# A change to a kernel

A Trainium2 kernel in raw Bass. Each change is traced through the code before it is run; then its result is given, and at the end why.

## The inputs

From the reference program:

~~~python
kernel_name = 'mk_sandwich_d1_jaxref_r8_e0248d'
_drawn_inputs = setup_inputs
def setup_inputs(seed: int=0):
    np.random.seed(seed)
    _w = jnp.asarray
    def _L0_attn_setup():
        import jax, jax.numpy as jnp
        import numpy as np
        B, T, C = (4, 512, 128)
        key = jax.random.key(seed)
        ks = jax.random.split(key, 6)
        s = 1.0 / np.sqrt(C)
        x = jax.random.normal(ks[0], (B, T, C), dtype=jnp.float32)
        Wi = jax.random.uniform(ks[1], (C, C), jnp.float32, -s, s)
        bi = jax.random.uniform(ks[2], (C,), jnp.float32, -s, s)
        Wr = jax.random.uniform(ks[3], (C, C), jnp.float32, -s, s)
        br = jax.random.uniform(ks[4], (C,), jnp.float32, -s, s)
        cap_lambda = jax.random.uniform(ks[5], (1,), jnp.float32, 0.9, 0.999)
        return {'x': x, 'Wi': Wi, 'bi': bi, 'Wr': Wr, 'br': br, 'cap_lambda': cap_lambda}
    _L0_attn_in = _L0_attn_setup()
    def _L0_ffn_setup():
        import jax, jax.numpy as jnp
        import numpy as np
        E = 32
        K = 4
        H = 128
        I = 96
        ROUTED_SCALING_FACTOR = 1.0
        key = jax.random.key(seed)
        k0, k1, k2, k3, k4, k5 = jax.random.split(key, 6)
        return {'hidden_states': jax.random.normal(k0, (1, 256, H), jnp.float32), 'gate_w': jax.random.normal(k1, (E, H), jnp.float32) * 0.02, 'w1': jax.random.normal(k2, (E, H, I), jnp.float32) * 0.02, 'w3': jax.random.normal(k3, (E, H, I), jnp.float32) * 0.02, 'w2': jax.random.normal(k4, (E, I, H), jnp.float32) * 0.02, 'e_bias': jax.random.normal(k5, (E,), jnp.float32) * 0.02}
    _L0_ffn_in = _L0_ffn_setup()
    _d = {'L0_attn_x': _L0_attn_in['x'], 'L0_attn_Wi': _L0_attn_in['Wi'], 'L0_attn_bi': _L0_attn_in['bi'], 'L0_attn_Wr': _L0_attn_in['Wr'], 'L0_attn_br': _L0_attn_in['br'], 'L0_attn_cap_lambda': _L0_attn_in['cap_lambda'], 'L0_ffn_gate_w': _L0_ffn_in['gate_w'], 'L0_ffn_w1': _L0_ffn_in['w1'], 'L0_ffn_w3': _L0_ffn_in['w3'], 'L0_ffn_w2': _L0_ffn_in['w2'], 'L0_ffn_e_bias': _L0_ffn_in['e_bias']}
    _x0 = _d['L0_attn_x']
    _d['L0_attn_x'] = jax.random.normal(jax.random.fold_in(jax.random.key(seed), 1), (16, 256, 128), dtype=_x0.dtype)
    del _x0
    return _d
def setup_inputs(seed=0):
    import zlib
    import numpy as np
    out = dict(_drawn_inputs(seed))
    spreads = {}
    factors = {'L0_attn_br': 4.451}
    for name, (base, spread) in spreads.items():
        noise = np.random.default_rng([zlib.crc32(name.encode()), seed]).standard_normal(out[name].shape)
        drawn = base * np.exp(spread * noise) if base else spread * noise
        out[name] = jnp.asarray(drawn.astype(out[name].dtype))
    for name, factor in factors.items():
        out[name] = (out[name] * factor).astype(out[name].dtype)
    return out
~~~

## The kernel

This version passes the check below. Parts that the changes do not touch are left out, as marked.

~~~python
from contextlib import ExitStack
import concourse.bass as bass
from concourse import mybir
ALU = mybir.AluOpType
ACT = mybir.ActivationFunctionType
AX_X = mybir.AxisListType.X
F32 = mybir.dt.float32
BF16 = mybir.dt.bfloat16
F16 = mybir.dt.float16
U32 = mybir.dt.uint32
I32 = mybir.dt.int32
P = 128
EPS = 1e-5
K = 4
GT = 4
HALVES = 2
SLOTS = 4
DVE_TABLES = 26
def sandwich_kernel(nc: bass.Bass, x, Wi, bi, Wr, br, cap, gate_w, w1, w3, w2, e_bias, out, xs, ys):
    B, T, C = x.shape
    E, _, I = w1.shape
    TILES = B * T // P
    G = TILES // GT
    GH = G // HALVES
    TH = TILES // HALVES
    GC = GT * P
    SEQ = T
    REGION = TH * P + P
    MAX_BLOCKS = ys[0].shape[0] // P
# ... lines 30 to 32 left out
    with ExitStack() as ctx:
        def sb(name, shape, dt=F32):
            return ctx.enter_context(nc.sbuf_tensor(name, shape, dt))
        def sem(name):
            return ctx.enter_context(nc.semaphore(name))
        bank = [ctx.enter_context(nc.psum_tensor(f"bank{i}", [P, 512], F32)) for i in range(8)]
# ... lines 39 to 52 left out
        before = sb("before", [P, P], BF16)
        ones = sb("ones", [P, P], BF16)
        iota_e, region_e, iota_p = sb("iota_e", [P, E]), sb("region_e", [P, E]), sb("iota_p", [P, 1])
        eps_c = sb("eps_c", [P, 1])
        zeros = sb("zeros", [P, P])
        x_sb = sb("x_sb", [P, TILES, C])
        xn2_all = sb("xn2_all", [P, TILES, C])
# ... lines 60 to 85 left out
        row_of = [sb(f"row_of{h}", [1, P], I32) for h in range(HALVES)]
        tail_of = [sb(f"tail_of{h}", [1, E], I32) for h in range(HALVES)]
        steps_of = [sb(f"steps_of{h}", [1, 1], I32) for h in range(HALVES)]
        xb = sb("xb", [P, SLOTS, C])
# ... lines 90 to 102 left out
        v_var1, a_std1, v_rstd1, v_shift1, a_xn, pe_xnT, a_xnT, pe_z, a_t, a_at, a_at2, a_gate = (sem(n) for n in (
            "v_var1", "a_std1", "v_rstd1", "v_shift1", "a_xn", "pe_xnT", "a_xnT", "pe_z", "a_t", "a_at", "a_at2", "a_gate"))
        v_gated, v_gx, v_scan, pe_h = (sem(n) for n in ("v_gated", "v_gx", "v_scan", "pe_h"))
        v_sth, v_varh, a_stdh, v_rstdh, v_shifth, a_hn, v_x1, v_st2, v_var2, a_std2, v_st1 = (sem(n) for n in (
            "v_sth", "v_varh", "a_stdh", "v_rstdh", "v_shifth", "a_hn", "v_x1", "v_st2", "v_var2", "a_std2", "v_st1"))
        v_rstd2, v_shift2, a_xn2, pe_x2T, a_x2T, a_x2c, pe_logit, a_th = (sem(n) for n in (
            "v_rstd2", "v_shift2", "a_xn2", "pe_x2T", "a_x2T", "a_x2c", "pe_logit", "a_th"))
        v_biased, v_top, v_top_i, v_top_f, v_hot, v_mask, v_add4, v_seen = (sem(n) for n in (
            "v_biased", "v_top", "v_top_i", "v_top_f", "v_hot", "v_mask", "v_add4", "v_seen"))
        v_chosen, v_wsel, v_wscore, v_wsum, v_winv, v_wt = (sem(n) for n in (
            "v_chosen", "v_wsel", "v_wscore", "v_wsum", "v_winv", "v_wt"))
        pe_pos, v_pos, v_picked, v_rowf, v_row = (sem(n) for n in ("pe_pos", "v_pos", "v_picked", "v_rowf", "v_row"))
        l_act, l_tab, l_mix = (sem(n) for n in ("l_act", "l_tab", "l_mix"))
        s_scat = [sem(f"s_scat{h}") for h in range(HALVES)]
        v_pack = sem("v_pack")
        pe_cnt, v_tcol, pe_tab, v_tab = sem("pe_cnt"), sem("v_tcol"), sem("pe_tab"), sem("v_tab")
        s_fill = [sem(f"s_fill{h}") for h in range(HALVES)]
        s_tail = [sem(f"s_tail{h}") for h in range(HALVES)]
        s_xb = [[sem(f"s_xb{h}_{u}") for u in range(SLOTS)] for h in range(HALVES)]
        s_ys = [[sem(f"s_ys{h}_{p}") for p in range(2)] for h in range(HALVES)]
        b_xT, b_xh, b_xl, b_gu, b_tanh, b_silu, b_act, b_ah, b_al, b_aT, b_aTc, b_y, b_yc = (
            [sem(f"{n}{h}") for h in range(HALVES)] for n in (
                "b_xT", "b_xh", "b_xl", "b_gu", "b_tanh", "b_silu", "b_act", "b_ah", "b_al", "b_aT", "b_aTc", "b_y", "b_yc"))
        v_wmax, pe_wmax, v_wrow, pe_wrow, v_wscale, a_wh, v_wl = (sem(n) for n in (
            "v_wmax", "pe_wmax", "v_wrow", "pe_wrow", "v_wscale", "a_wh", "v_wl"))
        s_yk = [sem(f"s_yk{g}") for g in range(G)]
        c_ve, c_std, c_rstd, s_fin, c_fin = (sem(n) for n in ("c_ve", "c_std", "c_rstd", "s_fin", "c_fin"))
        s_out = sem("s_out")
        def ge(eng, s, n):
            if not isinstance(n, int) or n > 0:
                eng.wait_ge(s, n)
        def wait_apart(eng, s, n):
            if not isinstance(n, int):
                eng.to_reg(n)
            eng.wait_ge(s_const, 2)
            eng.wait_ge(s, n)
        def steps_value(eng, h):
            eng.wait_ge(v_tab, h + 1)
            return eng.value_load(steps_of[h][0:1, 0:1], min_val=TH * K // SLOTS - 3, max_val=MAX_BLOCKS // SLOTS - 3)
        def rows_loader(eng, name, n):
            regs = [eng.alloc_register(f"{name}{i}") for i in range(n)]
            def load(table, at, top):
                eng.load(regs, table[0:1, bass.ds(at, n)])
                return [eng.snap(r, min_val=0, max_val=top) for r in regs]
            return load
        def stages(t=6, left=-1):
            return [n <= t and n > left for n in range(7)]
        block = ctx.enter_context(nc.Block())
        @block.sync
        def _(sp):
            sp.dma_start(x_sb[:, 0:GT, :], x_rows[:, 0:GT, :]).then_inc(s_x, 16)
            sp.dma_start(wi_raw[:], Wi).then_inc(s_wmix, 16)
            sp.dma_start(wr_raw[:], Wr).then_inc(s_wmix, 16)
            sp.dma_start(gate_raw[:], gate_w).then_inc(s_wmix, 16)
            with nc.allow_non_contiguous_dma(reason="one bias per channel"):
                sp.dma_start(bias_i[:], bi.rearrange("(p a) -> p a", a=1)).then_inc(s_small, 16)
                sp.dma_start(bias_r[:], br.rearrange("(p a) -> p a", a=1)).then_inc(s_small, 16)
                sp.dma_start(decay[:, 0:1], cap.rearrange("(a b) -> a b", a=1).to_broadcast([P, 1])).then_inc(s_small, 16)
                sp.dma_start(ebias[:], e_bias.rearrange("(a b) -> a b", a=1).to_broadcast([P, E])).then_inc(s_small, 16)
            for g in range(1, G):
                sp.wait_ge(s_x, 16 * g)
                sp.dma_start(x_sb[:, g * GT:(g + 1) * GT, :], x_rows[:, g * GT:(g + 1) * GT, :]).then_inc(s_x, 16)
            sp.wait_ge(s_const, 2)
            for h in range(HALVES):
                sp.dma_start(xs[h][E * REGION:E * REGION + SLOTS * P, :].rearrange("(n p) c -> p n c", p=P),
                             zeros[:].unsqueeze(1).to_broadcast([P, SLOTS, C])).then_inc(s_fill[h], 16)
                sp.dma_start(ys[h].rearrange("(n p) c -> p n c", p=P)[:, TH * K:, :],
                             zeros[:].unsqueeze(1).to_broadcast([P, MAX_BLOCKS - TH * K, C])).then_inc(s_fill[h], 16)
            four = rows_loader(sp, "row", SLOTS)
            def zero_tails(h):
                sp.wait_ge(v_tab, h + 1)
                with sp.Fori(0, E // 4) as e:
                    for r in four(tail_of[h], e * 4, E * REGION - P):
                        sp.dma_start(xs[h][bass.ds(r, P), :], zeros[:]).then_inc(s_tail[h], 16)
            def blocks(h, most_before):
                sp.wait_ge(s_fill[h], 32)
                sp.wait_ge(s_tail[h], 16 * E)
                sp.wait_ge(s_scat[h], 16 * TH * K)
                most = steps_value(sp, h)
                top = (E + 1) * REGION - P
                def load(r, u):
                    sp.dma_start(xb[:, u, :], xs[h][bass.ds(r, P), :]).then_inc(s_xb[h][u], 16)
                def store(q, p):
                    sp.wait_ge(b_yc[h], q * 2 + p + 1)
                    sp.dma_start(ys[h][bass.ds((q * SLOTS + 2 * p) * P, 2 * P), :].rearrange("(b p) c -> p b c", p=P),
                                 yb[:, p, :, :]).then_inc(s_ys[h][p], 16)
                def step(q, stored):
                    rows = four(row_of[h], q * SLOTS + SLOTS, top)
                    for p in range(2):
                        sp.wait_ge(b_xT[h], q * 2 + p + 1)
                        for u in (2 * p, 2 * p + 1):
                            load(rows[u], u)
                        if stored is not None:
                            store(stored, p)
                rows = four(row_of[h], 0, top)
                if h:
                    wait_apart(sp, b_xT[h - 1], most_before * 2 + 6)
                for u in range(SLOTS):
                    load(rows[u], u)
                step(0, None)
                step(1, None)
                with sp.Fori(0, most) as q:
                    step(q + 2, q)
                for q in range(3):
                    for p in range(2):
                        store(most + q, p)
                return most
            zero_tails(0)
            zero_tails(1)
            most_before = None
            for h in range(HALVES):
                most_before = blocks(h, most_before)
            for h in range(HALVES):
                for g in range(h * GH, h * GH + GH):
                    sp.wait_ge(c_fin, g + 1)
                    sp.dma_start(out_rows[:, g * GT:(g + 1) * GT, :], x_sb[:, g * GT:(g + 1) * GT, :]).then_inc(s_out, 16)
            sp.wait_ge(s_out, 16 * G)
        @block.gpsimd
        def _(pool):
            pool.memset(zeros[:], 0.0).then_inc(s_const, 1)
            pool.memset(ident[:], 0.0).then_inc(s_z0, 1)
            pool.memset(before[:], 1.0).then_inc(s_z0, 1)
            pool.memset(ones[:], 1.0)
            pool.memset(eps_c[:], EPS)
            pool.memset(ones_e[:], 1.0)
            pool.memset(seen[:], 0.0)
            pool.memset(ones_row[:], 1.0)
            pool.memset(wmax[:], 0.0)
            pool.iota(iota_e[:], pattern=[[1, E]], base=0, channel_multiplier=0, allow_small_or_imprecise_dtypes=True)
            pool.iota(region_e[:], pattern=[[REGION, E]], base=0, channel_multiplier=0, allow_small_or_imprecise_dtypes=True)
            pool.iota(iota_p[:], pattern=[[0, 1]], base=0, channel_multiplier=1, allow_small_or_imprecise_dtypes=True)
            pool.wait_ge(s_z0, 2)
            pool.affine_select(out=ident[:], in_=ident[:], compare_op=ALU.not_equal, fill=1.0, base=0,
                               pattern=[[-1, P]], channel_multiplier=1)
            pool.affine_select(out=before[:], in_=before[:], compare_op=ALU.is_ge, fill=0.0, base=-1,
                               pattern=[[1, P]], channel_multiplier=-1).then_inc(s_const, 1)
            for h in range(HALVES):
                for g in range(h * GH, h * GH + GH):
                    pool.wait_ge(v_row, g + 1)
                    pool.wait_ge(a_x2c, g + 1)
                    for j in range(GT):
                        for k in range(K):
                            pool.indirect_dma_start(
                                out=xs[h], out_offset=bass.IndirectOffsetOnAxis(
                                    ap=row_xs[:, (g * GT + j) * K + k:(g * GT + j) * K + k + 1], axis=0),
                                in_=xn2_all[:, g * GT + j, :],
                                in_offset=None).then_inc(s_scat[h], 16)
            for h in range(HALVES):
                steps = steps_value(pool, h)
                for p in range(2):
                    wait_apart(pool, s_ys[h][p], steps * 16 + 48)
                pool.wait_ge(v_wl, 1)
                pool.wait_ge(v_pack, (h + 1) * GH)
                for g in range(h * GH, h * GH + GH):
                    for j in range(GT):
                        for k in range(K):
                            pool.indirect_dma_start(
                                out=yk[h][:, g * GT + j - h * TH, k, :], out_offset=None, in_=ys[h],
                                in_offset=bass.IndirectOffsetOnAxis(ap=row_ys[:, (g * GT + j) * K + k:(g * GT + j) * K + k + 1], axis=0),
                            ).then_inc(s_yk[g], 16)
        @block.scalar
        def _(act):
            act.wait_ge(s_small, 64)
            act.wait_ge(s_wmix, 48)
            act.dma_start(w13_raw[:, :, 0, :], w1.rearrange("e h i -> h e i")).then_inc(s_wexp, 16)
            act.dma_start(w13_raw[:, :, 1, :], w3.rearrange("e h i -> h e i")).then_inc(s_wexp, 16)
            act.dma_start(w2_raw, w2.rearrange("e i h -> i e h")).then_inc(s_wexp, 16)
            act.activation(decay[:, 1:2], decay[:, 0:1], ACT.Abs).then_inc(l_act, 1)
            act.wait_ge(l_act, 1)
            act.activation(decay[:, 2:3], decay[:, 1:2], ACT.Exp, scale=-1.0).then_inc(l_act, 1)
            act.wait_ge(l_act, 2)
            act.activation(decay[:, 3:4], decay[:, 2:3], ACT.Ln, bias=1.0).then_inc(s_decay, 1)
            act.mul(bias_i[:], bias_i[:], 0.5)
            act.mul(bias_r[:], bias_r[:], 0.5).then_inc(s_bias, 1)
            act.wait_ge(s_bias, 1)
            act.wait_ge(s_decay, 2)
            act.wait_ge(s_const, 2)
            def norm(out, source, rstd, shift):
                for j in range(GT):
                    ins = act.activation(out[:, j, :], source(j), ACT.Identity, bias=shift[:, j:j + 1], scale=rstd[:, j:j + 1])
                return ins
            def norm_first(g):
                act.wait_ge(v_shift1, g + 1)
                ge(act, pe_xnT, g)
                norm(xn, lambda j: x_sb[:, bass.ds(g * GT + j, 1), :].rearrange("p a c -> p (a c)"),
                     rstd1, shift1).then_inc(a_xn, 1)
            def copy_first(g):
                act.wait_ge(pe_xnT, g + 1)
                ge(act, v_gated, g)
                ge(act, pe_z, g)
                act.copy(xnT[:], ps_xnT[:]).then_inc(a_xnT, 1)
            def gates(g):
                act.wait_ge(pe_z, g + 1)
                act.activation(ti[:], ps_zi[:], ACT.Tanh, bias=bias_i[:], scale=0.5)
                act.activation(tr[:], ps_zr[:], ACT.Tanh, bias=bias_r[:], scale=0.5).then_inc(a_t, 1)
                act.wait_ge(a_t, g + 1)
                ge(act, v_scan, g)
                act.activation(at[:], tr[:], ACT.Exp, bias=decay[:, 5:6], scale=decay[:, 5:6]).then_inc(a_at, 1)
                act.wait_ge(a_at, g + 1)
                act.activation(at2[:], at[:], ACT.Square).then_inc(a_at2, 1)
            def std_first(g):
                act.wait_ge(v_var1, g + 1)
                act.activation(std1[:], mv1[:, :, 1], ACT.Sqrt, bias=eps_c[:]).then_inc(a_std1, 1)
            def root(g):
                act.wait_ge(a_at2, g + 1)
                act.activation(bq[:], at2[:], ACT.Sqrt, bias=decay[:, 4:5], scale=-0.25).then_inc(a_gate, 1)
            def std_mixed(g):
                act.wait_ge(v_varh, g + 1)
                act.activation(stdh[:], mvh[:, :, 1], ACT.Sqrt, bias=eps_c[:]).then_inc(a_stdh, 1)
            def std_second(g):
                act.wait_ge(v_var2, g + 1)
                act.activation(std2[:], mv2[:, :, 1], ACT.Sqrt, bias=eps_c[:]).then_inc(a_std2, 1)
            def norm_mixed(g):
                act.wait_ge(v_shifth, g + 1)
                norm(hn, lambda j: ps_h[:, j * P:(j + 1) * P], rstdh, shifth).then_inc(a_hn, 1)
            def norm_second(g):
                act.wait_ge(v_shift2, g + 1)
                ge(act, pe_x2T, g)
                ge(act, a_x2c, g)
                norm(xn2, lambda j: x_sb[:, bass.ds(g * GT + j, 1), :].rearrange("p a c -> p (a c)"),
                     rstd2, shift2).then_inc(a_xn2, 1)
            def copy_second(g):
                act.wait_ge(pe_x2T, g + 1)
                ge(act, pe_logit, g)
                act.copy(xn2T[:], ps_x2T[:]).then_inc(a_x2T, 1)
            def keep_second(g):
                act.wait_ge(a_xn2, g + 1)
                act.copy(xn2_all[:, bass.ds(g * GT, GT), :], xn2[:]).then_inc(a_x2c, 1)
            def scores(g):
                act.wait_ge(pe_logit, g + 1)
                ge(act, v_chosen, g)
                act.activation(th[:].rearrange("p j e -> p (j e)"), ps_logit[:, 0:GT * E], ACT.Tanh,
                               scale=0.5).then_inc(a_th, 1)
            def step(s, mix, nxt, old, sec, rt):
                if rt:
                    scores(s - 3)
                if mix:
                    gates(s)
                if nxt:
                    std_first(s + 1)
                if mix:
                    root(s)
                if old:
                    std_mixed(s - 1)
                if sec:
                    std_second(s - 2)
                    norm_second(s - 2)
                if old:
                    norm_mixed(s - 1)
                if nxt:
                    norm_first(s + 1)
                if sec:
                    copy_second(s - 2)
                if nxt:
                    copy_first(s + 1)
                if sec:
                    keep_second(s - 2)
# ... lines 360 to 366 left out
            act.activation(w2_h[:], w2_raw, ACT.Identity, scale=wscale[0:I, 1:2]).then_inc(a_wh, 1)
            with act.Fori(4, G - 1) as s:
                step(s, True, True, True, True, True)
            for s in range(G - 1, G + 3):
                step(s, s < G, False, s <= G, s <= G + 1, True)
            for h in range(HALVES):
# ... lines 373 to 395 left out
                for t in range(6):
                    slot(t, t % 2, stages(t))
                with act.Fori(1, most + 1) as q:
                    for p in range(2):
                        slot(q * 2 + 4 + p, p, stages())
# ... lines 401 to 406 left out
        def _(dve):
            def bn(source, st):
                for j in range(GT):
                    ins = dve.bn_stats(st[:, j, :], source(j))
                return ins
            def aggregate(st, mv):
                for j in range(GT):
                    ins = dve.bn_aggr(mv[:, j, :], st[:, j, :])
                return ins
            def x_tile(g):
                return lambda j: x_sb[:, bass.ds(g * GT + j, 1), :].rearrange("p a c -> p (a c)")
            def stats_first(g):
                wait_apart(dve, s_x, 16 * (g + 1))
                bn(x_tile(g), st1).then_inc(v_st1, 1)
            def var_first(g):
                wait_apart(dve, v_st1, g + 1)
                ge(dve, v_shift1, g)
                aggregate(st1, mv1).then_inc(v_var1, 1)
            def rstd(g, a_std, r, std, v_rstd):
                dve.wait_ge(a_std, g + 1)
                dve.reciprocal(r[:], std[:]).then_inc(v_rstd, 1)
            def shift(g, v_rstd, r, mv, out, v_shift):
                dve.wait_ge(v_rstd, g + 1)
                dve.scalar_tensor_tensor(out=out[:], in0=mv[:, :, 0], scalar=-1.0, in1=r[:],
                                         op0=ALU.mult, op1=ALU.mult).then_inc(v_shift, 1)
            def recur(g):
                dve.wait_ge(a_gate, g + 1)
                dve.scalar_tensor_tensor(out=gated[:], in0=ti[:], scalar=1.0, in1=xnT[:],
                                         op0=ALU.add, op1=ALU.mult).then_inc(v_gated, 1)
                dve.wait_ge(v_gated, g + 1)
                dve.tensor_tensor(gx[:], bq[:], gated[:], ALU.mult).then_inc(v_gx, 1)
            def scan(g):
                dve.wait_ge(v_gx, g + 1)
                ge(dve, pe_h, g)
                for t in range(0, GC, SEQ):
                    ins = dve.tensor_tensor_scan(hT[:, t:t + SEQ], at[:, t:t + SEQ], gx[:, t:t + SEQ], 0.0,
                                                 ALU.mult, ALU.add)
                ins.then_inc(v_scan, 1)
            def add_mixed(g):
                dve.wait_ge(a_hn, g + 1)
                dve.tensor_tensor(x_sb[:, bass.ds(g * GT, GT), :], x_sb[:, bass.ds(g * GT, GT), :], hn[:],
                                  ALU.add).then_inc(v_x1, 1)
            def choose(g):
                dve.wait_ge(a_th, g + 1)
                dve.scalar_tensor_tensor(out=biased[:], in0=th[:], scalar=0.5,
                                         in1=ebias_half[:].unsqueeze(1).to_broadcast([P, GT, E]),
                                         op0=ALU.mult, op1=ALU.add).then_inc(v_biased, 1)
            def best(g):
                wait_apart(dve, v_biased, g + 1)
                for j in range(GT):
                    ins = dve.max(top[:, j, :], biased[:, j, :])
                ins.then_inc(v_top, 1)
            def best_experts(g):
                wait_apart(dve, v_top, g + 1)
                for j in range(GT):
                    ins = dve.max_index(top_i[:, j, :], top[:, j, :], biased[:, j, :])
                ins.then_inc(v_top_i, 1)
            def one_hot(g):
                dve.wait_ge(v_top_f, g + 1)
                dve.tensor_tensor(hot_all[:, bass.ds(g * GT, GT), :, :],
                                  iota_e[:].unsqueeze(1).unsqueeze(1).to_broadcast([P, GT, K, E]),
                                  top_f[:].unsqueeze(3).to_broadcast([P, GT, K, E]), ALU.is_equal).then_inc(v_hot, 1)
            def masks(g):
                wait_apart(dve, v_hot, g + 1)
                ge(dve, pe_pos, g)
                with nc.allow_low_precision(reason="a mask of zeros and ones"):
                    dve.tensor_reduce(mask[:], hot_all[:, bass.ds(g * GT, GT), :, :].rearrange("p j k e -> p j e k"),
                                      AX_X, ALU.add).then_inc(v_mask, 1)
            def weights_chosen(g):
                dve.tensor_tensor(chosen[:], hot_all[:, bass.ds(g * GT, GT), :, :],
                                  th[:].unsqueeze(2).to_broadcast([P, GT, K, E]), ALU.mult).then_inc(v_chosen, 1)
            def count(g, reset=0):
                dve.wait_ge(v_mask, g + 1)
                dve.tensor_reduce(add4[:], mask[:].rearrange("p j e -> p e j"), AX_X, ALU.add).then_inc(v_add4, 1)
                dve.wait_ge(v_chosen, g + 1)
                dve.tensor_reduce(wsel[:], chosen[:], AX_X, ALU.add).then_inc(v_wsel, 1)
                dve.wait_ge(pe_pos, g + 1)
                dve.tensor_tensor(pos[:], ps_pos[:, 0:GT * E].rearrange("p (j e) -> p j e", j=GT),
                                  region_e[:].unsqueeze(1).to_broadcast([P, GT, E]), ALU.add).then_inc(v_pos, 1)
                dve.wait_ge(v_add4, g + 1)
                with nc.allow_low_precision(reason="counts of at most 16"):
                    dve.tensor_tensor(seen[:], seen[:], add4[:], ALU.add).then_inc(v_seen, 1)
            def rows(g):
                dve.wait_ge(v_pos, g + 1)
                dve.tensor_tensor(picked[:], hot_all[:, bass.ds(g * GT, GT), :, :],
                                  pos[:].unsqueeze(2).to_broadcast([P, GT, K, E]), ALU.mult).then_inc(v_picked, 1)
                dve.wait_ge(v_wsel, g + 1)
                dve.tensor_scalar(wscore[:], wsel[:], 0.5, 0.5, ALU.mult, ALU.add).then_inc(v_wscore, 1)
                wait_apart(dve, v_picked, g + 1)
                group = row_f[:, bass.ds(g * GT, GT), :]
                dve.tensor_reduce(group, picked[:], AX_X, ALU.add).then_inc(v_rowf, 1)
                dve.wait_ge(v_wscore, g + 1)
                dve.tensor_reduce(wsum[:], wscore[:], AX_X, ALU.add).then_inc(v_wsum, 1)
                dve.wait_ge(v_rowf, g + 1)
                dve.tensor_copy(row_xs[:, bass.ds(g * GT * K, GT * K)].rearrange("p (j k) -> p j k", j=GT),
                                group).then_inc(v_row, 1)
                dve.wait_ge(v_wsum, g + 1)
                dve.reciprocal(winv[:], wsum[:]).then_inc(v_winv, 1)
            def step(s, mix, nxt, old, sec, rt):
                if rt:
                    choose(s - 3)
                if old:
                    wait_apart(dve, pe_h, s)
                    bn(lambda j: ps_h[:, j * P:(j + 1) * P], sth).then_inc(v_sth, 1)
                if rt:
                    best(s - 3)
                if old:
                    wait_apart(dve, v_sth, s)
                    aggregate(sth, mvh).then_inc(v_varh, 1)
                if rt:
                    best_experts(s - 3)
                if nxt:
                    stats_first(s + 1)
                if rt:
                    dve.wait_ge(v_top_i, s - 2)
                    dve.tensor_copy(top_f[:], top_i[:, :, 0:K]).then_inc(v_top_f, 1)
                if nxt:
                    var_first(s + 1)
                if rt:
                    one_hot(s - 3)
                    masks(s - 3)
                    weights_chosen(s - 3)
                    count(s - 3)
                    rows(s - 3)
                if sec:
                    rstd(s - 2, a_std2, rstd2, std2, v_rstd2)
                if rt:
                    dve.wait_ge(v_winv, s - 2)
                    dve.tensor_tensor(wt_all[:, bass.ds((s - 3) * GT, GT), :], wscore[:],
                                      winv[:].unsqueeze(2).to_broadcast([P, GT, K]), ALU.mult).then_inc(v_wt, 1)
                if old:
                    rstd(s - 1, a_stdh, rstdh, stdh, v_rstdh)
                if sec:
                    shift(s - 2, v_rstd2, rstd2, mv2, shift2, v_shift2)
                if nxt:
                    rstd(s + 1, a_std1, rstd1, std1, v_rstd1)
                if old:
                    shift(s - 1, v_rstdh, rstdh, mvh, shifth, v_shifth)
                if nxt:
                    shift(s + 1, v_rstd1, rstd1, mv1, shift1, v_shift1)
                if mix:
                    recur(s)
                if old:
                    add_mixed(s - 1)
                if mix:
                    scan(s)
                if old:
                    wait_apart(dve, v_x1, s)
                    bn(x_tile(s - 1), st2).then_inc(v_st2, 1)
                    wait_apart(dve, v_st2, s)
                    aggregate(st2, mv2).then_inc(v_var2, 1)
            def tables(h):
                n = [h * DVE_TABLES + 1]
                def link(ins):
                    n[0] += 1
                    ins.then_inc(l_tab, 1)
                    dve.wait_ge(l_tab, n[0])
                dve.wait_ge(pe_cnt, h + 1)
                link(dve.tensor_copy(cnt[:], ps_pos[:, 128:128 + E]))
                if h + 1 < HALVES:
                    dve.wait_ge(v_seen, (h + 1) * GH)
                    dve.memset(seen[:], 0.0).then_inc(v_seen, 1)
                link(dve.tensor_scalar(cnt_up[:], cnt[:], float(P - 1), None, ALU.add))
                link(dve.tensor_scalar(nblk_i[:], cnt_up[:], 7, None, ALU.logical_shift_right))
                link(dve.tensor_copy(nblk[:], nblk_i[:]))
                link(dve.tensor_tensor_scan(cum[:], ones_e[:], nblk[:], 0.0, ALU.mult, ALU.add))
                link(dve.tensor_scalar(past[:], cum[:], iota_p[:], None, ALU.is_le))
                link(dve.tensor_tensor(past_n[:], past[:], nblk[:], ALU.mult))
                link(dve.tensor_reduce(tcol[:, 0:1], past[:], AX_X, ALU.add))
                link(dve.tensor_reduce(tcol[:, 1:2], past_n[:], AX_X, ALU.add))
                link(dve.tensor_scalar(tcol[:, 2:3], tcol[:, 0:1], float(E - 1), None, ALU.min))
                link(dve.tensor_tensor(tcol[:, 3:4], iota_p[:], tcol[:, 1:2], ALU.subtract))
                link(dve.tensor_scalar(tcol[:, 4:5], tcol[:, 3:4], float(P), None, ALU.mult))
                link(dve.scalar_tensor_tensor(out=tcol[:, 5:6], in0=tcol[:, 0:1], scalar=float(REGION), in1=tcol[:, 4:5],
                                              op0=ALU.mult, op1=ALU.add))
                dve.tensor_tensor(past_n[:], cnt[:], region_e[:], ALU.add).then_inc(v_tcol, 1)
                link(dve.tensor_scalar(steps_u[:, 0:1], cum[0:1, E - 1:E], -1.0 - 2.0 * SLOTS, None, ALU.add))
                link(dve.tensor_scalar(steps_of[h][:], steps_u[:, 0:1], SLOTS.bit_length() - 1, None, ALU.logical_shift_right))
                dve.wait_ge(v_tcol, h + 1)
                dve.tensor_copy(tail_of[h][:], past_n[0:1, :])
                dve.wait_ge(pe_tab, h + 1)
                link(dve.tensor_copy(expert_of[h][:], ps_setup[0:1, 0:P]))
                dve.tensor_copy(row_of[h][:], ps_setup[0:1, P:2 * P]).then_inc(v_tab, 1)
                link(dve.tensor_tensor(past[:], cum[:], nblk[:], ALU.subtract))
                link(dve.scalar_tensor_tensor(out=pack[:], in0=past[:], scalar=float(P), in1=region_e[:],
                                              op0=ALU.mult, op1=ALU.subtract))
                for g in range(h * GH, (h + 1) * GH):
                    link(dve.tensor_tensor(picked[:], hot_all[:, g * GT:(g + 1) * GT, :, :],
                                           pack[:].unsqueeze(1).unsqueeze(1).to_broadcast([P, GT, K, E]), ALU.mult))
                    link(dve.tensor_reduce(wsel[:], picked[:], AX_X, ALU.add))
                    dve.tensor_tensor(row_ys[:, g * GT * K:(g + 1) * GT * K].rearrange("p (j k) -> p j k", j=GT),
                                      row_f[:, g * GT:(g + 1) * GT, :], wsel[:], ALU.add).then_inc(v_pack, 1)
                assert n[0] == (h + 1) * DVE_TABLES + 1
            def weights_max():
                dve.wait_ge(s_wexp, 48)
                dve.tensor_reduce(wmax[:, 0:1], w13_raw.rearrange("c e w i -> c (e w i)"), AX_X, ALU.max, apply_absolute_value=True)
                dve.tensor_reduce(wmax[0:I, 1:2], w2_raw.rearrange("i e c -> i (e c)"), AX_X, ALU.max,
                                  apply_absolute_value=True).then_inc(v_wmax, 1)
            def weights_scale():
                n = [0]
                def link(ins):
                    n[0] += 1
                    ins.then_inc(v_wrow, 1)
                    dve.wait_ge(v_wrow, n[0])
# ... lines 611 to 621 left out
            def weights_rest():
                dve.wait_ge(v_wscale, 1)
                for part, (lo, hi, raw) in enumerate(((w13_l[:], w13_h[:], w13_raw), (w2_l[:], w2_h[:], w2_raw))):
                    dve.wait_ge(a_wh, part + 1)
                    rows = raw.shape[0]
                    ins = dve.scalar_tensor_tensor(out=lo, in0=raw, scalar=wscale[0:rows, part:part + 1], in1=hi,
                                                   op0=ALU.mult, op1=ALU.subtract)
                ins.then_inc(v_wl, 1)
            stats_first(0)
            var_first(0)
            dve.wait_ge(s_small, 64)
            dve.memset(decay[:, 4:5], 0.25)
# ... lines 634 to 652 left out
            weights_scale()
            with dve.Fori(4, GH + 3) as s:
                step(s, True, True, True, True, True)
            weights_rest()
# ... lines 657 to 660 left out
            for h in range(HALVES):
# ... lines 662 to 688 left out
                for t in range(6):
                    slot(t, t // 2 - 2, t % 2, stages(t))
                with dve.Fori(1, most + 1) as q:
                    for p in range(2):
                        slot(q * 2 + 4 + p, q, p, stages())
# ... lines 694 to 698 left out
                def link(ins):
                    n[0] += 1
                    ins.then_inc(l_mix, 1)
                    wait_apart(dve, l_mix, n[0])
# ... lines 703 to 708 left out
                        y = yk[h][:, t - h * TH, k, :]
                        if k == 0:
                            ins = dve.tensor_scalar(mix[:, b, j, :], y, wt_all[:, t, 0:1], None, ALU.mult)
                        else:
                            ins = dve.scalar_tensor_tensor(out=mix[:, b, j, :], in0=y, scalar=wt_all[:, t, k:k + 1],
                                                           in1=mix[:, b, j, :], op0=ALU.mult, op1=ALU.add)
                    link(ins)
                link(bn(lambda j: mix[:, b, j, :], st3))
                aggregate(st3, mv3[:, b, :, :]).then_inc(c_ve, 1)
                assert n[0] == (g + 1) * (K + 1)
            def finish(g):
                b = g % 2
                dve.wait_ge(c_std, g + 1)
                dve.reciprocal(rstd3[:, b, :], std3[:, b, :]).then_inc(c_rstd, 1)
                dve.wait_ge(c_rstd, g + 1)
                for j in range(GT):
                    dve.tensor_scalar(mix[:, b, j, :], mix[:, b, j, :], mv3[:, b, j, 0:1], rstd3[:, b, j:j + 1],
                                      ALU.subtract, ALU.mult).then_inc(s_fin, 1)
                dve.wait_ge(s_fin, GT * (g + 1))
                dve.tensor_tensor(x_sb[:, g * GT:(g + 1) * GT, :], mix[:, b, :, :], x_sb[:, g * GT:(g + 1) * GT, :],
                                  ALU.add).then_inc(c_fin, 1)
            dve.tensor_scalar(wt_all[:], wt_all[:], wscale[:, 3:4], None, ALU.mult).then_inc(v_wt, 1)
            dve.wait_ge(v_wt, G + 1)
            for g in range(G):
                combine(g, g // GH)
                if g:
                    finish(g - 1)
            finish(G - 1)
        @block.tensor
        def _(pe):
            pe.wait_ge(s_const, 2)
            pe.wait_ge(s_wmix, 48)
            pe.transpose(ps_setup[:, 0:P], wi_raw[:], ident[:])
            pe.transpose(ps_setup[:, P:2 * P], wr_raw[:], ident[:])
            pe.transpose(ps_setup[:, 2 * P:2 * P + E], gate_raw[:], ident[0:E, 0:E]).then_inc(s_setT, 1)
            def turn_first(g):
                pe.wait_ge(a_xn, g + 1)
                ge(pe, a_xnT, g)
                for j in range(GT):
                    ins = pe.transpose(ps_xnT[:, j * P:(j + 1) * P], xn[:, j, :], ident[:])
                ins.then_inc(pe_xnT, 1)
            def mixer(g):
                pe.wait_ge(a_xnT, g + 1)
                pe.matmul(ps_zi[:], wiT[:], xnT[:], start=True, stop=True)
                pe.matmul(ps_zr[:], wrT[:], xnT[:], start=True, stop=True).then_inc(pe_z, 1)
            def mixed(g):
                pe.wait_ge(v_scan, g + 1)
                for j in range(GT):
                    ins = pe.transpose(ps_h[:, j * P:(j + 1) * P], hT[:, j * P:(j + 1) * P], ident[:])
                ins.then_inc(pe_h, 1)
            def turn_second(g):
                pe.wait_ge(a_xn2, g + 1)
                ge(pe, a_x2T, g)
                for j in range(GT):
                    ins = pe.transpose(ps_x2T[:, j * P:(j + 1) * P], xn2[:, j, :], ident[:])
                ins.then_inc(pe_x2T, 1)
            def router(g):
                pe.wait_ge(a_x2T, g + 1)
                ge(pe, a_th, g)
                for j in range(GT):
                    ins = pe.matmul(ps_logit[:, j * E:(j + 1) * E], xn2T[:, j * P:(j + 1) * P], gateT[:],
                                    start=True, stop=True)
                ins.then_inc(pe_logit, 1)
            def positions(g, reset):
                pe.wait_ge(v_mask, g + 1)
                ge(pe, v_seen, g + reset)
                for j in range(GT):
                    dst = ps_pos[:, j * E:(j + 1) * E]
                    pe.matmul(dst, ones[:], seen[:], start=True, stop=False)
                    for i in range(j):
                        pe.matmul(dst, ones[:], mask[:, i, :], start=False, stop=False)
                    ins = pe.matmul(dst, before[:], mask[:, j, :], start=False, stop=True)
                ins.then_inc(pe_pos, 1)
            def tables(h):
                pe.wait_ge(v_seen, (h + 1) * GH + h)
                pe.matmul(ps_pos[:, 128:128 + E], ones[:], seen[:], start=True, stop=True).then_inc(pe_cnt, 1)
                pe.wait_ge(v_tcol, h + 1)
                pe.transpose(ps_setup[0:1, 0:P], tcol[:, 2:3], ident[:])
                pe.transpose(ps_setup[0:1, P:2 * P], tcol[:, 5:6], ident[:]).then_inc(pe_tab, 1)
            def step(s, mix, nxt, sec, rt, reset=0):
                if rt:
                    positions(s - 3, reset)
                if sec:
                    turn_second(s - 2)
                if nxt:
                    turn_first(s + 1)
                if mix:
                    mixed(s)
                if sec:
                    router(s - 2)
                if nxt:
                    mixer(s + 1)
            turn_first(0)
            pe.wait_ge(s_wT, 2)
            mixer(0)
# ... lines 804 to 810 left out
            pe.matmul(ps_setup[:, 0:4], ones_row[:], wrow[:, 0:4], start=True, stop=True).then_inc(pe_wrow, 1)
            with pe.Fori(4, GH + 3) as s:
                step(s, True, True, True, True)
            tables(0)
# ... lines 815 to 817 left out
            pe.wait_ge(v_wl, 1)
            back_experts, gu_experts = rows_loader(pe, "expert_y", 4), rows_loader(pe, "expert_gu", 4)
            for h in range(HALVES):
                most = steps_value(pe, h)
# ... lines 822 to 824 left out
                def slot(t, q, p, on, e_gu, e_y):
# ... lines 826 to 831 left out
                    if on[1]:
# ... lines 833 to 835 left out
                        for b in range(2):
                            dst = ps_gu[o][:, b * 2 * I:(b + 1) * 2 * I]
                            w_h, w_l = (w[:, bass.ds(e_gu[b], 1), :, :].rearrange("c a w i -> c (a w i)")
                                        for w in (w13_h, w13_l))
                            pe.matmul(dst, xbT_h[:, o, b, :], w_h, start=True, stop=False)
# ... lines 841 to 843 left out
                    if on[4]:
# ... lines 845 to 847 left out
                        for b in range(2):
                            dst = ps_y[p][:, b * P:(b + 1) * P]
                            w_h, w_l = (w[:, bass.ds(e_y[b], 1), :].rearrange("i a c -> i (a c)") for w in (w2_h, w2_l))
                            pe.matmul(dst, aT[:, p, b, 0, :], w_h, start=True, stop=False)
                            pe.matmul(dst, aT[:, p, b, 0, :], w_l, start=False, stop=False)
# ... lines 853 to 862 left out
                def step(t, q, on0, on1):
                    e_y = back_experts(expert_of[h], q * SLOTS, E - 1) if on1[4] else [None] * 4
                    at = 0 if isinstance(q, int) and q == -2 else q * SLOTS + 6
                    e_gu = gu_experts(expert_of[h], at, E - 1)
                    if isinstance(q, int) and q == -2:
                        e_gu = [None] * 2 + e_gu[0:2]
                    slot(t, q, 0, on0, e_gu[0:2], e_y[0:2])
                    slot(t + 1, q, 1, on1, e_gu[2:4], e_y[2:4])
                for t in (0, 2, 4):
                    step(t, t // 2 - 2, stages(t), stages(t + 1))
                with pe.Fori(1, most + 1) as q:
                    step(q * 2 + 4, q, stages(), stages())
                for t in (0, 2):
                    step(most * 2 + 6 + t, most + 1 + t // 2, stages(left=t), stages(left=t + 1))
_INS = ["L0_attn_x", "L0_attn_Wi", "L0_attn_bi", "L0_attn_Wr", "L0_attn_br", "L0_attn_cap_lambda",
        "L0_ffn_gate_w", "L0_ffn_w1", "L0_ffn_w3", "L0_ffn_w2", "L0_ffn_e_bias"]
def kernel(**inputs):
    import numpy as _np
    import concourse.bacc as _bacc
    from concourse import mybir as _mybir
    from concourse.bass_utils import run_bass_kernel_spmd as _run
    nc = _bacc.Bacc("TRN2", target_bir_lowering=False, num_devices=1)
    arrays, args = {}, []
    for name in _INS:
        a = _np.ascontiguousarray(inputs[name])
        arrays[f"in_{name}_dram"] = a
        args.append(nc.dram_tensor(f"in_{name}_dram", a.shape, _mybir.dt.from_np(a.dtype), kind="ExternalInput").ap())
# ... lines 890 to 892 left out
    args.append(nc.dram_tensor("out_0_dram", shape, fp32, kind="ExternalOutput").ap())
    tokens = shape[0] * shape[1] // HALVES
    blocks = -(-(tokens * K // P + experts - 1) // SLOTS) * SLOTS
    for kind, rows in (("xs", (experts + 1) * (tokens + P)), ("ys", blocks * P)):
        args.append([nc.dram_tensor(f"{kind}{h}_dram", (rows, shape[2]), fp32, kind="Internal").ap() for h in range(HALVES)])
# ... lines 898 to 901 left out
~~~

## The check

Each version is built for the chip and then run in the instruction-level simulator with its race detector on. The run must end, and the outputs must be finite and agree with the reference within bounds. A version can fail by a data race, a semaphore race, a deadlock, NaN or inf, wrong values, a read of memory that it has not written, or a refusal by the build. The simulator fills memory that was never written with NaN and refuses most reads of bytes that still belong to an earlier tile. The race detector takes semaphore waits and drains, with what follows from them, as order. Queue order serves between TensorE's matmuls and transposes, except in the row-tile case below; on another engine it does not order a compute instruction's write after an earlier compute instruction's read, whatever the distance. It also counts as data races, when nothing orders them, two engines on one PSUM bank and 32-partition quadrant, reads included; two matmuls from different row tiles of one tiling mode into one bank and quadrant; and two Pool instructions in which different Q7 cores both read or both write the same 16 partitions, the cores being counted from each operand's start partition. A wait on an engine's compute instruction covers its earlier compute instructions. Most reads of SBUF or PSUM bytes last written under another tensor's name are refused, padding included.

## Change 1, to the kernel above

~~~diff
--- before.py
+++ after.py
@@ -147,6 +147,11 @@
             return load
         def stages(t=6, left=-1):
             return [n <= t and n > left for n in range(7)]
+        def zero_tails(eng, load_four, h):
+            eng.wait_ge(v_tab, h + 1)
+            with eng.Fori(0, E // 4) as e:
+                for r in load_four(tail_of[h], e * 4, E * REGION - P):
+                    eng.dma_start(xs[h][bass.ds(r, P), :], zeros[:]).then_inc(s_tail[h], 16)
         block = ctx.enter_context(nc.Block())
         @block.sync
         def _(sp):
@@ -169,11 +174,6 @@
                 sp.dma_start(ys[h].rearrange("(n p) c -> p n c", p=P)[:, TH * K:, :],
                              zeros[:].unsqueeze(1).to_broadcast([P, MAX_BLOCKS - TH * K, C])).then_inc(s_fill[h], 16)
             four = rows_loader(sp, "row", SLOTS)
-            def zero_tails(h):
-                sp.wait_ge(v_tab, h + 1)
-                with sp.Fori(0, E // 4) as e:
-                    for r in four(tail_of[h], e * 4, E * REGION - P):
-                        sp.dma_start(xs[h][bass.ds(r, P), :], zeros[:]).then_inc(s_tail[h], 16)
             def blocks(h, most_before):
                 sp.wait_ge(s_fill[h], 32)
                 sp.wait_ge(s_tail[h], 16 * E)
@@ -207,8 +207,7 @@
                     for p in range(2):
                         store(most + q, p)
                 return most
-            zero_tails(0)
-            zero_tails(1)
+            zero_tails(sp, four, 0)
             most_before = None
             for h in range(HALVES):
                 most_before = blocks(h, most_before)
@@ -247,6 +246,8 @@
                                     ap=row_xs[:, (g * GT + j) * K + k:(g * GT + j) * K + k + 1], axis=0),
                                 in_=xn2_all[:, g * GT + j, :],
                                 in_offset=None).then_inc(s_scat[h], 16)
+                if h:
+                    zero_tails(pool, rows_loader(pool, "tail", 4), h)
             for h in range(HALVES):
                 steps = steps_value(pool, h)
                 for p in range(2):
@@ -503,25 +504,23 @@
                 dve.wait_ge(v_wsum, g + 1)
                 dve.reciprocal(winv[:], wsum[:]).then_inc(v_winv, 1)
             def step(s, mix, nxt, old, sec, rt):
-                if rt:
-                    choose(s - 3)
                 if old:
                     wait_apart(dve, pe_h, s)
                     bn(lambda j: ps_h[:, j * P:(j + 1) * P], sth).then_inc(v_sth, 1)
-                if rt:
-                    best(s - 3)
+                if nxt:
+                    stats_first(s + 1)
                 if old:
                     wait_apart(dve, v_sth, s)
                     aggregate(sth, mvh).then_inc(v_varh, 1)
                 if rt:
+                    choose(s - 3)
+                if nxt:
+                    var_first(s + 1)
+                if rt:
+                    best(s - 3)
                     best_experts(s - 3)
-                if nxt:
-                    stats_first(s + 1)
-                if rt:
                     dve.wait_ge(v_top_i, s - 2)
                     dve.tensor_copy(top_f[:], top_i[:, :, 0:K]).then_inc(v_top_f, 1)
-                if nxt:
-                    var_first(s + 1)
                 if rt:
                     one_hot(s - 3)
                     masks(s - 3)
@@ -546,11 +545,10 @@
                     shift(s + 1, v_rstd1, rstd1, mv1, shift1, v_shift1)
                 if mix:
                     recur(s)
-                if old:
-                    add_mixed(s - 1)
                 if mix:
                     scan(s)
                 if old:
+                    add_mixed(s - 1)
                     wait_apart(dve, v_x1, s)
                     bn(x_tile(s - 1), st2).then_inc(v_st2, 1)
                     wait_apart(dve, v_st2, s)
@@ -753,6 +751,7 @@
                 pe.matmul(ps_zr[:], wrT[:], xnT[:], start=True, stop=True).then_inc(pe_z, 1)
             def mixed(g):
                 pe.wait_ge(v_scan, g + 1)
+                ge(pe, a_hn, g)
                 for j in range(GT):
                     ins = pe.transpose(ps_h[:, j * P:(j + 1) * P], hT[:, j * P:(j + 1) * P], ident[:])
                 ins.then_inc(pe_h, 1)
~~~

### Trace

1. The hunks in order.
 - (a, b) `zero_tails` becomes a shared helper taking `eng` and `load_four`. It touches `tail_of[h]`, `xs[h]`, `zeros` and `s_tail[h]`.
 - (c) SP keeps only `zero_tails(sp, four, 0)`, so its early wait for `v_tab` 2 goes.
 - (d) Pool runs `zero_tails` for h=1 after its scatters, with four registers named "tail".
 - (e) In DVE `step`, `choose` and `best` move later, and `stats_first` and `var_first` move earlier. These touch `st1`, `mv1`, `biased`, `top`, `sth` and `mvh`.
 - (f) `add_mixed(s - 1)` moves after `scan(s)`.
 - (g) PE `mixed` gains `ge(pe, a_hn, g)` before it writes `ps_h`.

2. Tail addresses, h=1. TILES = 16*256/128 = 32, GT = 4, G = 8, GH = 4, TH = 16, REGION = 16*128+128 = 2176. `tail_of` is `cnt + region_e`. Scattered rows for expert e run from e*2176 to e*2176+cnt-1. The tail covers the 128 rows from e*2176+cnt, with cnt at most 2048, so it ends at or before (e+1)*2176. No tail overlaps a scattered row or another tail. The fill starts at `E * REGION`, and the last tail ends at or below it. Unordered writes here are therefore disjoint bytes.

3. Does the moved DMA have its count? The loop runs E/4 = 8 trips of four DMAs, each adding 16: 8*4*16 = 512 = `16 * E`. SP's `sp.wait_ge(s_tail[h], 16 * E)` asks for 512. `s_tail[0]` is raised only from SP and `s_tail[1]` only from Pool, so no semaphore has mixed issuers. The full count means that all the data landed, which orders the `xs[1]` reads.

4. Are Pool's operands ready? `tail_of[1]` is copied by DVE before the instruction that carries `then_inc(v_tab, 1)`, and the wait for 2 covers earlier DVE instructions. `zeros` is a Pool memset and the DMA reads it. Pool has passed `pool.wait_ge(s_z0, 2)`, whose second increment sits on the later `before` memset, which covers `zeros`. The transfer is a plain fp32 copy with a dynamic DRAM row, issued from GpSimd; the Trainium skill's DMA page allows plain DMAs there. Pool already loads a register from SBUF in `steps_value`. The names "tail0" to "tail3" are new on that engine.

5. Can Pool's new block deadlock? It waits for `v_tab` 2 before it gathers for half 0. The old SP program waited for `v_tab` 2 in `zero_tails(1)` before any `blocks(0)` load, and it ended. So `v_tab` 2 is reachable without blocks or gathers. It does need PE and DVE routing of half 1, which needs no later Pool work: the h=1 scatters precede the new block and no one waits on them but SP. SP's `blocks(1)` waits for `s_tail[1]`, and no gather stands before that block on Pool. No cycle.

6. SP now enters `blocks(0)` after `v_tab` 1, while groups 4 to 7 are still being mixed. What might it touch too soon?
 - It waits for `s_fill[0]` 32, `s_tail[0]` 512 and `s_scat[0]` 16*64 = 1024.
 - It loads `steps_of[0]` and `row_of[0]`, which `tables(1)` does not write (index h=1).
 - It fills `xb[:, 0..3, :]`, a tensor of its own under that name, then stops at `b_xT[0]` 1.
 - `yb` is only read after `b_yc[0]`.
 
 For h=1, `steps_value(sp, 1)` waits for `v_tab` 2, and `wait_apart(sp, b_xT[h - 1], ...)` protects `xb`. The removed wait guarded nothing that these lines touch.

7. DVE step, middle trip s=5. `bn` into `sth` waits for `pe_h` 5. The last reader of `sth`, the group 3 aggregate, raised `v_varh` 4; ACT waited on it and DVE waited for `a_stdh` 4. `stats_first(6)` writes `st1`, last read by group 5's aggregate, and DVE waited for `a_std1` 6 in step 4. Closed.
 `aggregate(sth, mvh)` writes `mvh`, last read by `shift(3)` on DVE in step 4. `add_mixed(3)` waited for `a_hn` 4, whose ACT instruction followed a wait on `v_shifth` 4. So the read is done without help from `choose`'s `a_th` wait.
 `var_first(6)` waits for `v_st1` 7 and `v_shift1` 6. The latter covers `shift(5)`'s read of `mv1`, and `a_std1` 6 covers ACT's read.

8. Router chain, s=5, group 2. `choose(2)` waits for `a_th` 3 and writes `biased`, whose former reader `best_experts(1)` was followed by the `v_top_i` 2 wait. `best(2)` waits for `v_biased` 3, `best_experts(2)` for `v_top` 3, and the copy for `v_top_i` 3. The former reader of `top` is `best_experts(1)`, covered likewise; `top_i`'s former reader was covered by `v_top_f` in `one_hot`. On trips without `nxt`, `choose` and `best` stand adjacent, and the same waits hold.

9. Order of `scan(5)` and `add_mixed(4)`. Formerly `v_scan` 6 implied `a_hn` 5, and so kept PE from overwriting `ps_h` under ACT's `norm_mixed(4)`. Is that bank now exposed? PE's `mixed(5)` waits for `v_scan` 6 and then `a_hn` 5, which is exactly the read of group 4. DVE's read of `ps_h` precedes `scan(5)` with `v_sth` awaited. For g=0 the `ge` drops the wait, and nothing was read before; for g=7 it waits for 7, group 6's norm.
 `hT` is guarded by `ge(dve, pe_h, g)`.

10. Other effects of the swap. `hn` for group 5 is written after `v_shifth` 6, a DVE instruction of step 6, later than `add_mixed(4)` in step 5. `at` and `bq` are rewritten after `v_scan` 6, which lies after `v_gx` 6 was awaited. `ti` is guarded through `v_gated` in `copy_first`. `x_sb` statistics still follow `wait_apart(dve, v_x1, s)`. `st2`'s last reader was covered by `a_std2`. `mv2`, read by `shift(s - 2)`, is covered since `a_hn` s follows `norm_second`'s `v_shift2` wait on ACT's queue.

11. Cycle check for step s. ACT starts with `scores(s - 3)`, needing `pe_logit` from PE's step s-1, so `choose` is fed before ACT asks for `v_var1` s+2. ACT's `gates` needs `v_scan` s, from step s-1. DVE's `count` needs `pe_pos`, first in PE's step. ACT's `norm_mixed` precedes `norm_first`, and PE's `turn_first` precedes `mixed`, so whenever `nxt` holds `a_hn` s has already risen. At s=7, without `nxt`, `norm_mixed(6)` needs `v_shifth` 7, issued before `recur(7)`. No cycle.

12. Later reuse of PSUM banks: DVE's last `add_mixed(7)`, at step 8, waited for `a_hn` 8 and precedes the final counting for `tables(1)`, so PE's wait on `v_tcol` 2 covers it. The bank names for the block phase, and parts of `slot` and `combine`, are left out; their calls are unaltered.

13. Weighing: the riskiest new accesses are PE's write to `ps_h`, closed by `ge(pe, a_hn, g)`, and Pool's tail DMAs, closed by disjoint rows and `s_tail[1]` at 512. No fault was found; the remaining doubt is the builder's handling of the Pool loop. The forecast is a pass.

Verdict before the run: it passes the check (chance of passing: 88 in 100).

### Result

The version passed the check.

## Why change 1 passed

A near version failed with a data race:

~~~text
PsumBankConflict: PSUM bank conflict (core 0): PE WRITE(bank3) and the earlier Activation READ(bank3) both use PSUM bank 3, partitions 0-31, and nothing orders them: the earlier instruction is Activation instruction #178 and engine PE is only synchronized with Activation instructions through #174.
Prior Instruction I-1882 : ACT Activation out=[dt.float32@hn_set+384:[[512, 128], [1, 128]]] in=[dt.float32@bank3_set+384:[[512, 128], [1, 128]], dt.float32@shifth_set+3:[[4, 128], [1, 1]], dt.float32@rstdh_set+3:[[4, 128], [1, 1]], 0] func=ActivationFunctionType.Identity  update:S[a_hn]++1
[cut]
~~~

From that version to this one:

~~~diff
--- before.py
+++ after.py
@@ -752,4 +752,5 @@
             def mixed(g):
                 pe.wait_ge(v_scan, g + 1)
+                ge(pe, a_hn, g)
                 for j in range(GT):
                     ins = pe.transpose(ps_h[:, j * P:(j + 1) * P], hT[:, j * P:(j + 1) * P], ident[:])
~~~

The easiest place to break was `ps_h`. ACT's `norm_mixed` reads it and PE's `mixed` overwrites it with the next group's transposes. Before the change DVE ran `add_mixed(s - 1)`, which begins with `dve.wait_ge(a_hn, g + 1)`, ahead of `scan(s)`. PE's `pe.wait_ge(v_scan, g + 1)` therefore carried the end of ACT's read with it.

The change puts `scan(s)` first, so `v_scan` no longer says anything about `a_hn` for group s-1. The added `ge(pe, a_hn, g)` in `mixed` restores that order directly: for group g it asks for g increments, the last being that of group g-1's norm.

The near version lacks only this line. Its message names PE's write to bank3 against ACT's Identity read of bank3 at offset 384, writing `hn` and updating `a_hn`, with PE synchronized only through Activation instruction #174 while the read is #178. That is the fourth activation of `norm_mixed`. The message states the deciding rule, two engines on one PSUM bank and the same partitions with nothing ordering them; the PSUM page gives it for the chip too, as a `PSUM_COLLISION` error. Here the write could also replace values not yet read.

The trace in hindsight. The forecast was right. Step 9 decided it: it saw that `v_scan` had implied `a_hn` and that `ge(pe, a_hn, g)` replaces the implication. Step 11 showed that the new wait closes no cycle. Step 6 claims "The removed wait guarded nothing that these lines touch", and its reads of `steps_of[0]` and `row_of[0]` bear that out. The counts recompute: 8*4*16 = 512, 16*64 = 1024, REGION 2176. Step 6 misstates one thing: when `v_tab` reaches 1, groups 4 to 6 are no longer being mixed, because PE's `tables(0)` follows its loop over steps 4 to 6, whose `mixed(6)` waited for `v_scan` 7. Group 7's `recur` and scan and the later stages of groups 4 to 7 remain. Its conclusion does not depend on this. Step 12 notes that parts of `slot` and `combine` are left out. The pass settles, for the build and simulator, the doubt about Pool's loop with its own four registers; a chip run is not run.

To carry over. When an instruction that carries a wait is moved after a semaphore increment, list every engine that relied on that increment to imply the wait, above all a PE write into a PSUM bank that ACT still reads, and check that a direct wait, or another wait that implies it, replaces it.
